# A change to a kernel

A Trainium2 kernel in raw Bass. Each change is traced through the code before it is run; then its result is given, and at the end why.

## The inputs

The reference program's inputs, by name, type and shape:

~~~text
L0_attn_x: float32 [2, 1024, 512]
L0_attn_wq: float32 [512, 512]
L0_attn_bq: float32 [512]
L0_attn_wk: float32 [512, 512]
L0_attn_bk: float32 [512]
L0_attn_wv: float32 [512, 512]
L0_attn_bv: float32 [512]
L0_attn_wo: float32 [512, 512]
L0_attn_bo: float32 [512]
L0_ffn_W_router: float32 [512, 8]
L0_ffn_W_gate: float32 [512, 1376]
L0_ffn_W_up: float32 [512, 1376]
L0_ffn_W_down: float32 [1376, 512]
L0_ffn_sA_gate: float32 [512, 8]
L0_ffn_sB_gate: float32 [8, 1376]
L0_ffn_sA_up: float32 [512, 8]
L0_ffn_sB_up: float32 [8, 1376]
L0_ffn_sA_down: float32 [1376, 8]
L0_ffn_sB_down: float32 [8, 512]
L0_ffn_A_gate: float32 [8, 512, 8]
L0_ffn_B_gate: float32 [8, 8, 1376]
L0_ffn_A_up: float32 [8, 512, 8]
L0_ffn_B_up: float32 [8, 8, 1376]
L0_ffn_A_down: float32 [8, 1376, 8]
L0_ffn_B_down: float32 [8, 8, 512]
L0_ffn_expert_bias: float32 [8]
~~~

## The kernel

This version passes the check below. Parts that the changes do not touch are left out, as marked.

~~~python
import math
from contextlib import ExitStack
import concourse.bass as bass
from concourse import mybir
ALU = mybir.AluOpType
ACT = mybir.ActivationFunctionType
AXX = mybir.AxisListType.X
F32 = mybir.dt.float32
F32R = mybir.dt.float32r
P = 128
BATCH, SEQ, D = 2, 1024, 512
TOK = BATCH * SEQ
KD = D // P
TILES = TOK // P
TB = SEQ // P
GT = 4
GN = GT * P
GROUPS = TOK // GN
GB = GROUPS // BATCH
HEADS, DK = 16, 32
E, R = 8, 8
TOP_K = 2
ER = E * R
DFF = 1376
FC = -(-DFF // P)
NZ = 2 * ER + 2 * R + E
AUG = P + 1
UPW = 2 * KD * P
UPB = 2 * 2 * P
UPC = UPW + UPB
DNC = D + ER + R
SH = ER
SL = ER + R
SH2 = 96
EPS_LN, EPS = 1e-5, 1e-8
RSCALE = 1.0 / R
ROUTE_STEPS = 10
INPUTS = {
# ... lines 39 to 43 left out
def program(nc, dram, out, scr_hi, scr_lo, scr_z, scr_att):
    ctx = ExitStack()
    with ctx:
        def sem(name):
            return ctx.enter_context(nc.semaphore(name))
        def sb(name, shape, dt=F32):
            return ctx.enter_context(nc.sbuf_tensor(name, shape, dt))
# ... lines 51 to 54 left out
        kvacc = sb("kvacc", [P, BATCH, KD, AUG])
# ... lines 56 to 58 left out
        place = [-(-nc.sbuf_base // 32) * 32]
        def at(name, shape, dt=F32):
            size = 4 * math.prod(shape[1:])
            t = nc.alloc_sbuf_tensor_at(name, shape, dt, offset=place[0])
            place[0] += -(-size // 32) * 32
            assert place[0] <= nc.sbuf_usable_end, (name, place[0])
            return t
        up_at = place[0]
        up_raw = at("up_raw", [P, FC, UPC])
        base = place[0]
        LATE = -(-2 * KD * D // UPC)
        place[0] = up_at + 4 * (FC - LATE) * UPC
# ... lines 71 to 73 left out
        place[0] = base
# ... lines 75 to 82 left out
        m_l_at = place[0]
# ... lines 84 to 87 left out
        qf = at("qf", [P, KD, GN])
        qn_h = at("qn_h", [P, KD, GN], F32R)
        qn_l = at("qn_l", [P, KD, GN], F32R)
# ... lines 91 to 94 left out
        place[0] = m_l_at
        w_raw = at("w_raw", [P, 2, KD, D])
        raw_end = place[0]
        place[0] = end_at
# ... lines 99 to 103 left out
        place[0] = base
# ... lines 105 to 116 left out
        place[0] = raw_end
        kexp = at("kexp", [P, D])
        assert place[0] <= qf_at
        place[0] = qf_at
        kf = at("kf", [P, 2, D])
        vf = at("vf", [P, 2, KD, AUG])
# ... lines 123 to 126 left out
        place[0] = stage2_at
# ... lines 128 to 151 left out
        zst = at("zst", [P, 2, 2, P], F32R)
        zt = at("zt", [P, 2 * 2, P], F32R)
        assert place[0] <= end_at, (place[0], end_at)
        place[0] = base
        x4 = at("x4", [P, 2, 2, KD, GN], F32R)
        assert place[0] <= wq_at
        up_h = at("up_h", [P, 2, UPC], F32R)
        up_l = at("up_l", [P, 2, UPW], F32R)
        assert place[0] <= m_l_at, (place[0], m_l_at)
        dn_h = at("dn_h", [P, 2, DNC], F32R)
        dn_l = at("dn_l", [P, 2, DNC], F32R)
        z4 = at("z4", [P, 2 * 2, GN], F32R)
        silu = at("silu", [P, GN])
        hf = at("hf", [P, GN])
        hid_h = at("hid_h", [P, 2, GN], F32R)
        hid_l = at("hid_l", [P, 2, GN], F32R)
        res = at("res", [P, GT, D])
        zdc = at("zdc", [ER + R, GN])
# ... lines 170 to 173 left out
        bank = [ctx.enter_context(nc.psum_tensor(f"bank{i}", [P, 512], F32)) for i in range(2)]
        pair = ctx.enter_context(nc.psum_tensor("bank23", [P, 2, 512], F32))
        bank += [pair[:, 0, :], pair[:, 1, :]]
        bank += [ctx.enter_context(nc.psum_tensor(f"bank{i}", [P, 512], F32)) for i in range(4, 8)]
# ... lines 178 to 186 left out
        bn_done = sem("bn_done")
        rr_clear = sem("rr_clear")
        dene_done = sem("dene_done")
        late_clear = sem("late_clear")
        wset_h = sem("wset_h")
        wset_l = sem("wset_l")
        cleared = sem("cleared")
        xin_done = [sem("xin_even"), sem("xin_odd")]
        ln_stats = sem("ln_stats")
        ln_rstd = sem("ln_rstd")
        ln_done = sem("ln_done")
        xt_ready = sem("xt_ready")
        xth = sem("xth")
# ... lines 200 to 213 left out
        kvacc_done = sem("kvacc_done")
# ... lines 215 to 230 left out
        up_in = sem("up_in")
# ... lines 232 to 242 left out
        q_ready = sem("q_ready")
        qrelu_done = sem("qrelu_done")
        qmax_done = sem("qmax_done")
        qexp_done = sem("qexp_done")
        q_done = sem("q_done")
# ... lines 248 to 253 left out
        qn_done = sem("qn_done")
        qnh_done = sem("qnh_done")
        qnl_done = sem("qnl_done")
# ... lines 257 to 262 left out
        z4_in = sem("z4_in")
        res_in = sem("res_in")
        uph_done = sem("uph_done")
        upl_done = sem("upl_done")
# ... lines 267 to 269 left out
        u_ready = sem("u_ready")
        silu_done = sem("silu_done")
        h_done = sem("h_done")
        hidh_done = sem("hidh_done")
        hidl_done = sem("hidl_done")
# ... lines 275 to 287 left out
        def wait(eng, s, value):
            if not isinstance(value, int) or value > 0:
                eng.wait_ge(s, value)
        def tiles(eng, body, before={}):
            body(0, 0, 0)
            with eng.Fori(0, TILES // 2 - 2) as p:
                body(2 * p + 1, p, 1)
                body(2 * p + 2, p + 1, 0)
            for t in range(TILES - 3, TILES):
                if t in before:
                    before[t]()
                body(t, t // 2, t % 2)
        def ahead(t, n):
            return not isinstance(t, int) or t + n < TILES
        block = ctx.enter_context(nc.Block())
        @block.sync
        def _(sp):
            def load_x(t, s):
                sp.dma_start(xin[:, s, :], dram["x"][bass.ds(t * P, P), :]).then_inc(xin_done[s], 16)
# ... lines 307 to 314 left out
            def x3_load(g):
                sp.dma_start(x3_h[:].bitcast(F32), scr_hi[:, :, bass.ds(g * GN, GN)]).then_inc(x3_in, 16)
                sp.dma_start(x3_l[:].bitcast(F32), scr_lo[:, :, bass.ds(g * GN, GN)]).then_inc(x3_in, 16)
            def store_z(t):
                sp.wait_ge(zt_done, t + 1)
                sp.dma_start(scr_z[:, :, bass.ds(t * P, P)], zt[:].bitcast(F32)).then_inc(scr_zd, 16)
            def stage1(t, s, more=True):
                if more:
                    sp.wait_ge(ln_done, t + 2)
                    load_x(t + 3, 1 - s)
                sp.wait_ge(xtl, t + 1)
                sp.dma_start(scr_hi[:, :, bass.ds(t * P, P)], xt_h[:, s].bitcast(F32)).then_inc(scr_x[s], 16)
                sp.dma_start(scr_lo[:, :, bass.ds(t * P, P)], xt_l[:, s].bitcast(F32)).then_inc(scr_x[s], 16)
# ... lines 328 to 333 left out
            def load_ffn(c):
                sp.dma_start(up_raw[:, bass.ds(c, 1)], dram["ffn_up"][:, bass.ds(c, 1)]).then_inc(up_in, 16)
                sp.dma_start(dn_raw[:, bass.ds(c, 1)], dram["ffn_dn"][:, bass.ds(c, 1)]).then_inc(dn_in, 16)
# ... lines 337 to 351 left out
            store_z(TILES - 2)
            store_z(TILES - 1)
            def x4_load(g):
                for i, src in enumerate((scr_hi, scr_lo)):
                    sp.dma_start(x4[:, bass.ds(g % 2, 1), i].rearrange("p o k n -> p (o k) n").bitcast(F32),
                                 src[:, :, bass.ds(g * GN, GN)]).then_inc(x4_in, 16)
            def x3r_load(t, s):
                sp.dma_start(x3r[:, s, :], dram["x"][bass.ds(t * P, P), :]).then_inc(x3r_in[s], 16)
            def att_store(g, more):
                for j in range(GT):
                    t = g * GT + j
                    sp.wait_ge(att_done, t + 1)
                    sp.dma_start(scr_att[bass.ds(t * P, P), :], x3r[:, j, :]).then_inc(att_out, 16)
                if more:
                    sp.wait_ge(att_out, 16 * GT * (g + 1))
                    for j in range(GT):
                        x3r_load((g + 1) * GT + j, j)
            sp.wait_ge(q_ready, KD)
            x3_load(1)
            sp.wait_ge(bdn_done, 1)
# ... lines 372 to 377 left out
            with sp.Fori(0, GROUPS - 2) as g:
                sp.wait_ge(q_ready, KD * (g + 2))
                x3_load(g + 2)
                load_ffn(g + FC - GROUPS + 2)
                att_store(g, True)
            sp.wait_ge(q_ready, KD * GROUPS)
            x4_load(0)
            att_store(GROUPS - 2, True)
            att_store(GROUPS - 1, False)
            def z4_load(g):
                sp.dma_start(z4[:].bitcast(F32), scr_z[:, :, bass.ds(g * GN, GN)]).then_inc(z4_in, 16)
            def res_load(g):
                sp.dma_start(res[:], scr_att[bass.ds(g * GN, GN), :].rearrange("(j p) n -> p j n", p=P)).then_inc(res_in, 16)
            def store(g):
                for j in range(GT):
                    sp.wait_ge(o_done, g * GT + j + 1)
                    sp.dma_start(out[bass.ds((g * GT + j) * P, P), :], res[:, j, :]).then_inc(out_done, 16)
            z4_load(0)
            res_load(0)
            with sp.Fori(0, GROUPS - 1) as g:
                sp.wait_ge(u_ready, g * FC + 1)
                sp.wait_ge(x4_in, 32 * (g + 1))
                x4_load(g + 1)
                sp.wait_ge(u_ready, (g + 1) * FC + 1)
                z4_load(g + 1)
                store(g)
                sp.wait_ge(out_done, 16 * GT * (g + 1))
                res_load(g + 1)
            store(GROUPS - 1)
            sp.wait_ge(out_done, 16 * TILES)
        @block.gpsimd
        def _(pool):
            for c, value in ((epsln, EPS_LN), (one, 1.0), (minus, -1.0), (eps, EPS), (lora_rank, float(R))):
                nc.gpsimd.memset(c[:], value)
            nc.gpsimd.memset(mhalf[:], -0.5).then_inc(pool1, 1)
            pool.wait_ge(pool1, 1)
            def rstd_of(t):
                pool.wait_ge(ln_stats, t + 1)
                nc.gpsimd.tensor_tensor(vare[:], mv[:, 1:2], epsln[:], ALU.add).then_inc(pool1, 1)
                pool.wait_ge(pool1, t + 2)
                nc.gpsimd.tensor_tensor(rstd[:], vare[:], mhalf[:], ALU.pow).then_inc(ln_rstd, 1)
            tt = nc.gpsimd.tensor_tensor
            def links(t):
                done = 0
                def link(ins):
                    nonlocal done
                    done += 1
                    ins.then_inc(route_step, 1)
                    pool.wait_ge(route_step, t * ROUTE_STEPS + done)
                return link
            def route(t):
# ... lines 429 to 449 left out
            pool.dma_start(earlier[:].rearrange("p a b -> p (a b)"),
                           dram["earlier"].rearrange("o a b -> o (a b)").to_broadcast([P, E * E])).then_inc(consts_in, 16)
            pool.dma_start(bq_c[:], dram["bq"]).then_inc(consts_in, 16)
            rstd_of(1)
            with pool.Fori(0, TILES - 2) as t:
# ... lines 455 to 458 left out
            def key_sums(g):
                wait(pool, den_ready, g)
                nc.gpsimd.tensor_copy(kcur[:], ksel[:, bass.ds(g // GB, 1)].rearrange("p o k n -> p (o k) n")
                                      ).then_inc(kcur_done, 1)
            def residual(g):
                for j in range(GT):
                    pool.wait_ge(x3r_in[j], 16 * (g + 1))
                    nc.gpsimd.tensor_tensor(x3r[:, j, :], x3r[:, j, :], bo_b[:], ALU.add).then_inc(xbo_done, 1)
            pool.wait_ge(bdn_done, 1)
            pool.wait_ge(ksel_done, BATCH)
            key_sums(0)
            residual(0)
            with pool.Fori(1, GROUPS) as g:
                key_sums(g)
                residual(g)
        @block.scalar
        def _(act):
            def round_to(dst, src):
                return nc.scalar.activation(dst, src, ACT.Copy)
            def shared_cols(st):
                return st[:, :, 1, SH:].rearrange("p a (b c) -> p a b c", c=32)[:, :, :, 0:R]
            def tokens_hi(t, s, uses):
                act.wait_ge(xt_ready, t + 1)
                wait(act, scr_x[s], 32 * uses)
                round_to(xt_h[:, s].rearrange("p k n -> p (k n)"), ps_xt[:]).then_inc(xth, 1)
            def lora_hi(t):
                act.wait_ge(zf_done, t + 1)
                round_to(zst[:, :, :, 0:ER], zf[:].unsqueeze(2).to_broadcast([P, 2, 2, ER]))
                round_to(shared_cols(zst), zs[:].unsqueeze(2).to_broadcast([P, 2, 2, R])).then_inc(zhi_done, 1)
            def lora_out(t):
                act.wait_ge(zt_ready, t + 1)
                act.wait_ge(scr_zd, 16 * (t + 1))
                round_to(zt[:].rearrange("p k n -> p (k n)"), ps_zt[:]).then_inc(zt_done, 1)
# ... lines 492 to 509 left out
            for k in range(KD):
                round_to(wk_h[:, k], w_raw[:, 0, k]).then_inc(wset_h, 1)
                if k == 0:
                    tokens_hi(0, 0, 0)
            act.wait_ge(wv_in, 16)
            round_to(wv_h[:], w_raw[:, 1]).then_inc(wset_h, 1)
            act.wait_ge(a_in, 16)
            round_to(a_h[:], a_raw[:]).then_inc(wset_h, 1)
            act.wait_ge(cleared, 1)
            def before_last_tiles():
                act.wait_ge(s2_in, 96)
                round_to(wo_h[:], w_raw[:, 0]).then_inc(w2_h, 1)
            tiles(act, stage1, {TILES - 3: before_last_tiles})
            def kvt_hi(b):
                act.wait_ge(kvt_ready, b + 1)
                wait(act, m_ready, b * KD)
                round_to(kvt_h[:].rearrange("p k n -> p (k n)"), ps_kvt[:]).then_inc(kvt_h_done, 1)
            def m_hi(b, cs):
                for c in cs:
                    act.wait_ge(m_ready, b * KD + c + 1)
                    round_to(m_h[:, b, c], ps_m[b][c][:]).then_inc(m_h_done, 1)
            kvt_hi(0)
            act.wait_ge(z_ready, TILES)
            for s in range(2):
                act.wait_ge(scr_x[s], 32 * TILES // 2)
            round_to(wq_h[:], w_raw[:, 1]).then_inc(w2_h, 1)
            def queries(g, cs=range(KD)):
                for c in cs:
                    n = g * KD + c
                    act.wait_ge(q_ready, n + 1)
                    wait(act, q_done, n - 1)
                    nc.scalar.activation(qexp[:, c % 2, :], ps_q[c % 2][:], ACT.Relu, scale=-1.0,
                                         bias=nbq[:, c:c + 1]).then_inc(qrelu_done, 1)
                    act.wait_ge(qrelu_done, n + 1)
                    nc.scalar.activation(qexp[:, c % 2, :], qexp[:, c % 2, :], ACT.Exp, scale=-1.0).then_inc(qexp_done, 1)
            def normalised(g):
                act.wait_ge(rden_done, g + 1)
                round_to(rr[0:HEADS, :], den[0:HEADS, :]).then_inc(rr_h, 1)
                if isinstance(g, int):
                    m_hi(1, range(KD))
                wait(act, att_ready, g * GT)
                for c in range(KD):
                    act.wait_ge(qn_done, g * KD + c + 1)
                    round_to(qn_h[:, c, :], qf[:, c, :]).then_inc(qnh_done, 1)
            m_hi(0, (0, 1))
            round_to(hrow[:], hrow_raw[:]).then_inc(w2_h, 1)
            act.wait_ge(nbq_done, 1)
            queries(0, (0,))
            m_hi(0, (2, 3))
            round_to(bdn[:], bdn_raw[:]).then_inc(w2_h, 1)
            kvt_hi(1)
            lora_hi(TILES - 1)
            queries(0, (1,))
            lora_out(TILES - 1)
            queries(0, (2, 3))
            act.wait_ge(rr_clear, 1)
            normalised(0)
            with act.Fori(1, GROUPS) as g:
                queries(g)
                normalised(g)
            def split_up(c, s, through):
                act.wait_ge(u_ready, through + 1)
                round_to(up_h[:, s, :], up_raw[:, bass.ds(c, 1), :].rearrange("p o n -> p (o n)")).then_inc(uph_done, 1)
            def split_dn(c, s, through):
                act.wait_ge(d_done, through + 1)
                round_to(dn_h[:, s, :], dn_raw[:, bass.ds(c, 1), :].rearrange("p o n -> p (o n)")).then_inc(dnh_done, 1)
            def chunk(n, c, s, first=False, last=False, before=None):
                if not last:
                    split_up(c + 1, 1 - s, n)
                split_dn(c, s, n if first else n - 1)
                act.wait_ge(g_ready, n + 1)
                act.wait_ge(h_done, n + 1)
                nc.scalar.activation(silu[:], ps_g[:], ACT.Silu).then_inc(silu_done, 1)
                if before is not None:
                    stack_hi(before)
                act.wait_ge(h_done, n + 2)
                round_to(hid_h[:, s, :], hf[:]).then_inc(hidh_done, 1)
                if last:
                    split_up(0, 0, n + 1)
            def lora_copy(g):
                act.wait_ge(d_done, (g + 1) * FC + 1)
                round_to(zdc[:], ps_zd[0:ER + R, :]).then_inc(zdc_done, 1)
            def stack_hi(g):
                act.wait_ge(zdf_done, g + 1)
                round_to(zdst[:, :, :, 0:ER], zdf[:].unsqueeze(2).to_broadcast([P, GT, 2, ER]))
                round_to(shared_cols(zdst), zds[:].unsqueeze(2).to_broadcast([P, GT, 2, R])).then_inc(zdh_done, 1)
            def stack_out(g):
                act.wait_ge(zdt_ready, g + 1)
                round_to(zdt[:, 0].rearrange("p k n -> p (k n)"), ps_t[:])
                round_to(zdt[:, 1].rearrange("p k n -> p (k n)"), ps_zd[:]).then_inc(zdt_done, 1)
            def group(g, before=None):
                n = g * FC
                if before is not None:
                    lora_copy(before)
                chunk(n, 0, 0, first=True, before=before)
                if before is not None:
                    stack_out(before)
                chunk(n + 1, 1, 1)
                with act.Fori(0, (FC - 3) // 2) as i:
                    chunk(n + 2 * i + 2, 2 * i + 2, 0)
                    chunk(n + 2 * i + 3, 2 * i + 3, 1)
                chunk(n + FC - 1, FC - 1, 0, last=True)
            act.wait_ge(q_ready, GROUPS * KD)
            act.wait_ge(up_in, 16 * FC)
            act.wait_ge(dn_in, 16 * FC)
            split_up(0, 0, 0)
            act.sem_inc(hidh_done, 1)
            act.wait_ge(att_done, TILES)
            nc.scalar.activation(silu[:, 0:1], ident[:, 0:1], ACT.Silu).then_inc(silu_done, 1)
            group(0)
            with act.Fori(1, GROUPS) as g:
                group(g, before=g - 1)
            lora_copy(GROUPS - 1)
            stack_hi(GROUPS - 1)
            stack_out(GROUPS - 1)
        @block.vector
        def _(dve):
            def sub(dst, a, b):
                return nc.vector.tensor_tensor(dst, a, b.bitcast(F32), ALU.subtract)
            def clear():
                nc.vector.memset(kvacc[:], 0.0).then_inc(kvacc_done, 1)
                nc.vector.memset(zst[:].bitcast(F32), 0.0)
                nc.vector.memset(vf[:, :, :, P:AUG], 1.0).then_inc(cleared, 1)
                dve.wait_ge(cleared, 1)
            def stats_of(t, s, uses):
                dve.wait_ge(xin_done[s], 16 * (uses + 1))
                nc.vector.bn_stats(stats[:], xin[:, s, :]).then_inc(bn_done, 1)
                dve.wait_ge(bn_done, t + 1)
                wait(dve, ln_done, t)
                nc.vector.memset(spare[:], 0.0)
                nc.vector.bn_aggr(mv[:], stats[:]).then_inc(ln_stats, 1)
            def normalise(t, s):
                dve.wait_ge(ln_rstd, t + 1)
                wait(dve, xt_ready, t)
                nc.vector.tensor_scalar(xn[:], xin[:, s, :], mv[:, 0:1], rstd[:], ALU.subtract, ALU.mult
                                        ).then_inc(ln_done, 1)
            def tokens_lo(t, s):
                dve.wait_ge(xth, t + 1)
                sub(xt_l[:, s].rearrange("p k n -> p (k n)"), ps_xt[:], xt_h[:, s].rearrange("p k n -> p (k n)")
                    ).then_inc(xtl, 1)
            def key_values(t, pair):
                dve.wait_ge(kv_ready, t + 1)
                acc = kvacc[:, bass.ds(pair // (TB // 2), 1)].rearrange("p o (a b) n -> p (o a) (b n)", b=2)
                nc.vector.tensor_tensor(acc, acc, ps_kv[:, :, 0:2 * AUG], ALU.add).then_inc(kvacc_done, 1)
                dve.wait_ge(kvacc_done, pair + 2)
            def stack_lo(st, zf_, zs_):
                sub(st[:, :, 0, ER:2 * ER], zf_[:], st[:, :, 0, 0:ER])
                return sub(st[:, :, 1, SL:SL + R], zs_[:], st[:, :, 1, SH:SH + R])
            def compare(t):
                dve.wait_ge(rden1_done, t + 1)
                nc.vector.reciprocal(score[:], rden1[:]).then_inc(score_done, 1)
                dve.wait_ge(score_done, 2 * t + 1)
                nc.vector.tensor_tensor(biased[:], score[:], eb_b[:], ALU.add).then_inc(score_done, 1)
                dve.wait_ge(score_done, 2 * t + 2)
                other = biased[:].unsqueeze(1).to_broadcast([P, E, E])
                own = biased[:].unsqueeze(2).to_broadcast([P, E, E])
                nc.vector.tensor_tensor(gt[:], other, own, ALU.is_gt)
                nc.vector.tensor_tensor(eq[:], other, own, ALU.is_equal).then_inc(ahead_done, 1)
            def select(t):
                dve.wait_ge(rank_done, t + 1)
                nc.vector.scalar_tensor_tensor(sel[:], rank[:], float(TOP_K), score[:], ALU.is_lt, ALU.mult
                                               ).then_inc(sel_done, 1)
            def lora_weighted(t):
                dve.wait_ge(route_done, t + 1)
                nc.vector.tensor_scalar(zs[:], zraw[:, 2 * ER:2 * ER + 2 * R].rearrange("p (a r) -> p a r", a=2),
                                        RSCALE, None, ALU.mult)
                weight = wtok[:, bass.ds(t, 1), :].unsqueeze(3).to_broadcast([P, 1, E, R])
                for a in range(2):
                    last = nc.vector.tensor_tensor(
                        zf[:, a:a + 1].rearrange("p a (e r) -> p a e r", e=E),
                        zraw[:, a * ER:(a + 1) * ER].rearrange("p (a e r) -> p a e r", a=1, e=E), weight, ALU.mult)
                last.then_inc(zf_done, 1)
            def lora_lo(t):
                dve.wait_ge(zf_done, t + 1)
                dve.wait_ge(zhi_done, t + 1)
                stack_lo(zst, zf, zs).then_inc(zst_done, 1)
# ... lines 686 to 710 left out
            for k in range(KD):
                dve.wait_ge(wset_h, k + 1)
                sub(wk_l[:, k], w_raw[:, 0, k], wk_h[:, k]).then_inc(wset_l, 1)
                if k == 0:
                    tokens_lo(0, 0)
            stats_of(1, 1, 0)
            normalise(1, 1)
            dve.wait_ge(wset_h, KD + 1)
            sub(wv_l[:], w_raw[:, 1], wv_h[:]).then_inc(wset_l, 1)
            dve.wait_ge(wset_h, KD + 2)
            sub(a_l[:], a_raw[:], a_h[:]).then_inc(wset_l, 1)
            clear()
            dve.wait_ge(consts_in, 96)
            def before_last_tiles():
                dve.wait_ge(w2_h, 1)
                sub(wo_l[:], w_raw[:, 0], wo_h[:]).then_inc(w2_l, 1)
            def heads_of(b):
                for c in range(KD):
                    nc.vector.scalar_tensor_tensor(kvm[:, b, c, :], bv_b[:, c * P:(c + 1) * P], kvacc[:, b, c, P:AUG],
                                                   kvacc[:, b, c, 0:P], ALU.mult, ALU.add).then_inc(kvb_done, 1)
                dve.wait_ge(kvb_done, (b + 1) * KD)
                nc.vector.tensor_tensor(kvm[:, b], kvm[:, b], hmask[:].unsqueeze(1).to_broadcast([P, KD, P]),
                                        ALU.mult).then_inc(kvm_done, 1)
            nc.vector.tensor_scalar(nbq[:], bq_c[:], -1.0, None, ALU.mult).then_inc(nbq_done, 1)
            tiles(dve, stage1, {TILES - 3: before_last_tiles, TILES - 1: lambda: heads_of(0)})
            key_values(TILES - 1, TILES // 2 - 1)
            def kvt_lo(b):
                dve.wait_ge(kvt_h_done, b + 1)
                sub(kvt_l[:].rearrange("p k n -> p (k n)"), ps_kvt[:], kvt_h[:].rearrange("p k n -> p (k n)")
                    ).then_inc(kvt_l_done, 1)
            def m_lo(b, cs):
                for c in cs:
                    dve.wait_ge(m_h_done, b * KD + c + 1)
                    sub(m_l[:, b, c], ps_m[b][c][:], m_h[:, b, c]).then_inc(m_l_done, 1)
            def queries(g, cs=range(KD)):
                for c in cs:
                    n = g * KD + c
                    dve.wait_ge(qrelu_done, n + 1)
                    nc.vector.tensor_scalar(qf[:, c, :], ps_q[c % 2][:], bq_c[:, c:c + 1], 0.0, ALU.add, ALU.max
                                            ).then_inc(qmax_done, 1)
                    dve.wait_ge(qmax_done, n + 1)
                    dve.wait_ge(qexp_done, n + 1)
                    nc.vector.tensor_tensor(qf[:, c, :], qf[:, c, :], qexp[:, c % 2, :], ALU.add).then_inc(q_done, 1)
            def attention(g, js):
                for j in js:
                    t = g * GT + j
                    dve.wait_ge(att_ready, t + 1)
                    dve.wait_ge(xbo_done, t + 1)
                    nc.vector.tensor_tensor(x3r[:, j, :], x3r[:, j, :], ps_att[j % 2][:], ALU.add
                                            ).then_inc(att_done, 1)
            def group(g, first=False):
                if not first:
                    queries(g)
                    attention(g - 1, (0, 1))
                dve.wait_ge(den_ready, g + 1)
                nc.vector.tensor_scalar(den[0:HEADS, :], ps_den[0:HEADS, :], EPS, None, ALU.add).then_inc(dene_done, 1)
                dve.wait_ge(dene_done, g + 1)
                nc.vector.reciprocal(den[0:HEADS, :], den[0:HEADS, :]).then_inc(rden_done, 1)
                dve.wait_ge(rden_done, g + 1)
                dve.wait_ge(rr_h, g + 1)
                sub(rr[DK:DK + HEADS, :], den[0:HEADS, :], rr[0:HEADS, :]).then_inc(rr_done, 1)
                if first:
                    m_lo(1, range(KD))
                    dve.wait_ge(scr_zd, 16 * (TILES + 1))
                else:
                    attention(g - 1, (2, 3))
                def scaled(c):
                    dve.wait_ge(exp_ready, g * KD + c + 1)
                    nc.vector.tensor_tensor(qf[:, c, :], qf[:, c, :], ps_exp[c % 2][:], ALU.mult).then_inc(qn_done, 1)
                scaled(0)
                for c in range(KD):
                    if c + 1 < KD:
                        scaled(c + 1)
                    dve.wait_ge(qn_done, g * KD + c + 1)
                    dve.wait_ge(qnh_done, g * KD + c + 1)
                    sub(qn_l[:, c, :], qf[:, c, :], qn_h[:, c, :]).then_inc(qnl_done, 1)
            kvt_lo(0)
            dve.wait_ge(w2_h, 2)
            sub(wq_l[:], w_raw[:, 1], wq_h[:]).then_inc(w2_l, 1)
            heads_of(1)
            m_lo(0, (0, 1))
            compare(TILES - 1)
# ... lines 793 to 804 left out
            last.then_inc(bdn_done, 1)
            queries(0, (1, 2, 3))
            dve.wait_ge(bdn_done, 1)
            nc.vector.memset(rr[:].bitcast(F32), 0.0).then_inc(rr_clear, 1)
            dve.wait_ge(rr_clear, 1)
            group(0, first=True)
            with dve.Fori(1, GROUPS) as g:
                group(g)
            dve.sem_inc(h_done, 1)
            dve.sem_inc(hidl_done, 1)
            def split_up(c, s, nth):
                raw = up_raw[:, bass.ds(c, 1), :].rearrange("p o n -> p (o n)")
                dve.wait_ge(uph_done, nth)
                sub(up_l[:, s, :], raw[:, 0:UPW], up_h[:, s, 0:UPW])
                for r0, r1 in ((0, ER), (SH2, P)):
                    rows = up_h[r0:r1, s, UPW:].rearrange("p (a b n) -> p a b n", a=2, b=2)[:, :, 1]
                    last = sub(rows, raw[r0:r1, UPW:].rearrange("p (a b n) -> p a b n", a=2, b=2)[:, :, 1], rows)
                last.then_inc(upl_done, 1)
            def split_dn(c, s, nth):
                dve.wait_ge(dnh_done, nth)
                sub(dn_l[:, s, :], dn_raw[:, bass.ds(c, 1), :].rearrange("p o n -> p (o n)"), dn_h[:, s, :]
                    ).then_inc(dnl_done, 1)
            def chunk(n, c, s, last=False, due=None):
                if not last:
                    split_up(c + 1, 1 - s, n + 2)
                split_dn(c, s, n + 1)
                if due is not None:
                    due()
                dve.wait_ge(silu_done, n + 2)
                dve.wait_ge(u_ready, n + 2)
                dve.wait_ge(hidl_done, n + 1)
                nc.vector.tensor_tensor(hf[:], ps_u[:], silu[:], ALU.mult).then_inc(h_done, 1)
                dve.wait_ge(h_done, n + 2)
                dve.wait_ge(hidh_done, n + 2)
                sub(hid_l[:, s, :], hf[:], hid_h[:, s, :]).then_inc(hidl_done, 1)
                if last:
                    split_up(0, 0, n + 2)
            def lora_rows(g):
                dve.wait_ge(zdr_ready, g + 1)
                zd = ps_t[:, 0:GT * (ER + R)].rearrange("p (j n) -> p j n", j=GT)
                nc.vector.tensor_scalar(zds[:], zd[:, :, ER:], RSCALE, None, ALU.mult)
                nc.vector.tensor_tensor(zdf[:].rearrange("p j (e r) -> p j e r", e=E),
                                        zd[:, :, 0:ER].rearrange("p j (e r) -> p j e r", e=E),
                                        wtok[:, bass.ds(g * GT, GT), :].unsqueeze(3).to_broadcast([P, GT, E, R]),
                                        ALU.mult).then_inc(zdf_done, 1)
                dve.wait_ge(zdf_done, g + 1)
                dve.wait_ge(zdh_done, g + 1)
                stack_lo(zdst, zdf, zds).then_inc(zdst_done, 1)
            def results(g):
                dve.wait_ge(res_in, 16 * (g + 1))
                for j in range(GT):
                    dve.wait_ge(o_ready, g * GT + j + 1)
                    nc.vector.tensor_tensor(res[:, j, :], res[:, j, :], ps_out[j][:], ALU.add).then_inc(o_done, 1)
            def late_group(g, before=None):
                n = g * FC
                chunk(n, 0, 0, due=None if before is None else lambda: lora_rows(before))
                if before is None:
                    dve.wait_ge(att_out, 16 * TILES)
                    nc.vector.memset(zdst[:].bitcast(F32), 0.0).then_inc(late_clear, 1)
                    dve.wait_ge(late_clear, 1)
                chunk(n + 1, 1, 1, due=None if before is None else lambda: results(before))
                with dve.Fori(0, (FC - 3) // 2) as i:
                    chunk(n + 2 * i + 2, 2 * i + 2, 0)
                    chunk(n + 2 * i + 3, 2 * i + 3, 1)
                chunk(n + FC - 1, FC - 1, 0, last=True)
            dve.wait_ge(q_ready, GROUPS * KD)
            dve.wait_ge(qnl_done, GROUPS * KD)
            split_up(0, 0, 1)
            attention(GROUPS - 1, range(GT))
            dve.wait_ge(att_done, TILES)
            late_group(0)
            with dve.Fori(1, GROUPS) as g:
                late_group(g, before=g - 1)
            lora_rows(GROUPS - 1)
            results(GROUPS - 1)
        @block.tensor
        def _(pe):
            def product(dst, lhs, rhs, start, stop, **kw):
                (lh, ll), (rh, rl) = lhs, rhs
                nc.tensor.matmul(dst, lh, rh, start=start, stop=False, **kw)
                nc.tensor.matmul(dst, lh, rl, start=False, stop=False, **kw)
                return nc.tensor.matmul(dst, ll, rh, start=False, stop=stop, **kw)
            def tile_of(dst, s, wh, wl, by_chunk=False):
                for k in range(KD):
                    if by_chunk:
                        pe.wait_ge(wset_l, k + 1)
                    last = product(dst, (xt_h[:, s, k, :], xt_l[:, s, k, :]), (wh[:, k, :], wl[:, k, :]),
                                   k == 0, k == KD - 1)
                return last
            def transpose_tokens(t):
                pe.wait_ge(ln_done, t + 1)
                wait(pe, xtl, t)
                for k in range(KD):
                    last = nc.tensor.transpose(ps_xt[:, k * P:(k + 1) * P], xn[:, k * P:(k + 1) * P], ident[:])
                last.then_inc(xt_ready, 1)
            def keys_by_values(t, pair, s):
                pe.wait_ge(kf_done, t + 1)
                pe.wait_ge(vf_done, t + 1)
                if s == 0:
                    pe.wait_ge(kvacc_done, pair + 1)
                for c in range(KD):
                    last = nc.tensor.matmul(ps_kv[:, c // 2, (c % 2) * AUG:(c % 2 + 1) * AUG],
                                            kf[:, s, c * P:(c + 1) * P], vf[:, s, c, :],
                                            start=(s == 0 and c % 2 == 0), stop=(s == 1), skip_group_check=True)
                last.then_inc(kv_ready, 1)
            def lora_transposed(t):
                pe.wait_ge(zst_done, t + 1)
                for k in range(4):
                    last = nc.tensor.transpose(ps_zt[:, k * P:(k + 1) * P], zst[:, k // 2, k % 2, :].bitcast(F32), ident[:])
                last.then_inc(zt_ready, 1)
# ... lines 915 to 937 left out
            def kv_transposed(b):
                pe.wait_ge(kvm_done, b + 1)
                wait(pe, kvt_l_done, b)
                for c in range(KD):
                    last = nc.tensor.transpose(ps_kvt[:, c * P:(c + 1) * P], kvm[:, b, c, :], ident[:])
                last.then_inc(kvt_ready, 1)
            def m_of(b, cs):
                pe.wait_ge(kvt_l_done, b + 1)
                pe.wait_ge(w2_l, 1)
                for c in cs:
                    if b == 0:
                        wait(pe, m_l_done, c - 1)
                    product(ps_m[b][c][:], (kvt_h[:, c, :], kvt_l[:, c, :]), (wo_h[:, c, :], wo_l[:, c, :]),
                            True, True).then_inc(m_ready, 1)
            kv_transposed(0)
            keys_by_values(TILES - 1, TILES // 2 - 1, 1)
            def queries(g, cs=range(KD)):
                if 0 in cs:
                    pe.wait_ge(x3_in, 32 * (g + 1))
                for c in cs:
                    wait(pe, qmax_done, g * KD + c - 1)
                    for k in range(KD):
                        cols = slice(c * P, (c + 1) * P)
                        last = product(ps_q[c % 2][:], (wq_h[:, k, cols], wq_l[:, k, cols]), (x3_h[:, k, :], x3_l[:, k, :]),
                                       k == 0, k == KD - 1)
                    last.then_inc(q_ready, 1)
            def denominators(g):
                pe.wait_ge(kcur_done, g + 1)
                pe.wait_ge(q_done, (g + 1) * KD)
                wait(pe, rden_done, g)
                for c in range(KD):
                    last = nc.tensor.matmul(ps_den[0:HEADS, :], kcur[:, c, :], qf[:, c, :], start=(c == 0), stop=(c == KD - 1))
                last.then_inc(den_ready, 1)
            def expand(g, cs):
                pe.wait_ge(rr_done, g + 1)
                for c in cs:
                    wait(pe, qn_done, g * KD + c - 1)
                    nc.tensor.matmul(ps_exp[c % 2][:], hrow[:, c, :], rr[:], start=True, stop=True).then_inc(exp_ready, 1)
            def attention(g, js):
                pe.wait_ge(qnl_done, (g + 1) * KD)
                for j in js:
                    t = g * GT + j
                    if j >= 2:
                        pe.wait_ge(att_done, t - 1)
                    for c in range(KD):
                        rhs = [m[:, bass.ds(g // GB, 1), c, :].rearrange("p o n -> p (o n)") for m in (m_h, m_l)]
                        cols = slice(j * P, (j + 1) * P)
                        last = product(ps_att[j % 2][:], (qn_h[:, c, cols], qn_l[:, c, cols]), rhs, c == 0, c == KD - 1)
                    last.then_inc(att_ready, 1)
# ... lines 987 to 1004 left out
            def group3(g, more=True):
                queries(g, (1, 2, 3))
                attention(g - 1, (0, 1))
                denominators(g)
                attention(g - 1, (2, 3))
                expand(g, (0, 1))
                if more:
                    queries(g + 1, (0,))
                expand(g, (2, 3))
            with pe.Fori(1, GROUPS - 1) as g:
                group3(g)
            group3(GROUPS - 1, more=False)
            attention(GROUPS - 1, range(GT))
            def gate_or_up(g, n, s, a, first=False):
                dst, free, ready = ((ps_g, silu_done, g_ready), (ps_u, h_done, u_ready))[a]
                pe.wait_ge(upl_done, n + 1)
                if first:
                    pe.wait_ge(x4_in, 32 * (g + 1))
                pe.wait_ge(free, n + 1)
                for k in range(KD):
                    cols = slice((a * KD + k) * P, (a * KD + k + 1) * P)
                    rhs = [x4[:, bass.ds(g % 2, 1), i, k, :].rearrange("p o n -> p (o n)") for i in range(2)]
                    product(dst[:], (up_h[:, s, cols], up_l[:, s, cols]), rhs, k == 0, False)
                if first:
                    pe.wait_ge(z4_in, 16 * (g + 1))
                for b in range(2):
                    col = UPW + (a * 2 + b) * P
                    last = nc.tensor.matmul(dst[:], up_h[:, s, col:col + P], z4[:, a * 2 + b, :],
                                            start=False, stop=(b == 1))
                last.then_inc(ready, 1)
            def gate_up(g, n, s):
                gate_or_up(g, n, s, 0)
                gate_or_up(g, n, s, 1)
# ... lines 1038 to 1051 left out
            def lora_rows(g):
                pe.wait_ge(zdc_done, g + 1)
                for j in range(GT):
                    last = nc.tensor.transpose(ps_t[:, j * (ER + R):(j + 1) * (ER + R)], zdc[:, j * P:(j + 1) * P],
                                               ident[0:ER + R, 0:ER + R])
                last.then_inc(zdr_ready, 1)
            def lora_stack(g):
                pe.wait_ge(zdst_done, g + 1)
                for b, dst in enumerate((ps_t, ps_zd)):
                    for j in range(GT):
                        last = nc.tensor.transpose(dst[:, j * P:(j + 1) * P], zdst[:, j, b, :].bitcast(F32), ident[:])
                last.then_inc(zdt_ready, 1)
            def lora_add(g):
                pe.wait_ge(zdt_done, g + 1)
                for j in range(GT):
                    for b in range(2):
                        last = nc.tensor.matmul(ps_out[j][:], zdt[:, b, j, :], bdn[:, b, :], start=False, stop=(b == 1),
                                                skip_group_check=True)
                    last.then_inc(o_ready, 1)
            def group(g, before=None):
                n = g * FC
                gate_or_up(g, n, 0, 0, first=True)
                if before is None:
                    pe.wait_ge(att_done, TILES)
                else:
                    lora_rows(before)
                gate_or_up(g, n, 0, 1)
                if before is not None:
                    lora_stack(before)
                gate_or_up(g, n + 1, 1, 0)
                if before is not None:
                    lora_add(before)
                gate_or_up(g, n + 1, 1, 1)
                down(g, n, 0, first=True)
                with pe.Fori(0, (FC - 3) // 2) as i:
                    gate_up(g, n + 2 * i + 2, 0)
                    down(g, n + 2 * i + 1, 1)
                    gate_up(g, n + 2 * i + 3, 1)
                    down(g, n + 2 * i + 2, 0)
                gate_up(g, n + FC - 1, 0)
                down(g, n + FC - 2, 1)
                down(g, n + FC - 1, 0, last=True)
# ... lines 1094 to 1099 left out
def kernel(**inputs):
# ... lines 1101 to 1106 left out
    def chunked(w):
        return np.ascontiguousarray(w.reshape(-1, P, w.shape[1]).transpose(1, 0, 2))
    def padded(w, rows, cols):
        full = np.zeros((rows, cols), f32)
        full[:w.shape[0], :w.shape[1]] = w
        return full
    def experts_in(a):
        return a.transpose(1, 0, 2).reshape(a.shape[1], ER)
    def experts_out(b):
        return b.reshape(ER, b.shape[2])
    def blocks(b, shared):
        full = np.zeros((P, 2, b.shape[1]), f32)
        full[0:ER, 0] = full[ER:2 * ER, 0] = full[0:ER, 1] = b
        full[SH:SH + R, 1] = full[SL:SL + R, 1] = full[SH2:SH2 + R, 1] = shared
        return full
# ... lines 1122 to 1153 left out
    for name, shape in INPUTS.items():
        feeds[f"in_{name}"] = np.ascontiguousarray(arrays[name])
        assert feeds[f"in_{name}"].shape == shape
        dram[name] = nc.dram_tensor(f"in_{name}", shape, F32, kind="ExternalInput").ap()
    out = nc.dram_tensor("out_0", (TOK, D), F32, kind="ExternalOutput").ap()
    scr_hi = nc.dram_tensor("scr_hi", (P, KD, TOK), F32, kind="Internal").ap()
    scr_lo = nc.dram_tensor("scr_lo", (P, KD, TOK), F32, kind="Internal").ap()
    scr_z = nc.dram_tensor("scr_z", (P, 4, TOK), F32, kind="Internal").ap()
    scr_att = nc.dram_tensor("scr_att", (TOK, D), F32, kind="Internal").ap()
# ... lines 1163 to 1166 left out
~~~

## The check

Each version is built for the chip and then run in the instruction-level simulator with its race detector on. The run must end, and the outputs must be finite and agree with the reference within bounds. A version can fail by a data race, a semaphore race, a deadlock, NaN or inf, wrong values, a read of memory that it has not written, or a refusal by the build. The simulator fills memory that was never written with NaN and refuses most reads of bytes that still belong to an earlier tile.

## Change 1, to the kernel above

~~~diff
--- before.py
+++ after.py
@@ -158,9 +158,10 @@
         up_h = at("up_h", [P, 2, UPC], F32R)
         up_l = at("up_l", [P, 2, UPW], F32R)
         assert place[0] <= m_l_at, (place[0], m_l_at)
+        z4 = at("z4", [P, 2 * 2, GN], F32R)
+        assert place[0] <= m_l_at + 4 * KD * D
         dn_h = at("dn_h", [P, 2, DNC], F32R)
         dn_l = at("dn_l", [P, 2, DNC], F32R)
-        z4 = at("z4", [P, 2 * 2, GN], F32R)
         silu = at("silu", [P, GN])
         hf = at("hf", [P, GN])
         hid_h = at("hid_h", [P, 2, GN], F32R)
@@ -355,6 +356,8 @@
                 for i, src in enumerate((scr_hi, scr_lo)):
                     sp.dma_start(x4[:, bass.ds(g % 2, 1), i].rearrange("p o k n -> p (o k) n").bitcast(F32),
                                  src[:, :, bass.ds(g * GN, GN)]).then_inc(x4_in, 16)
+            def z4_load(g):
+                sp.dma_start(z4[:].bitcast(F32), scr_z[:, :, bass.ds(g * GN, GN)]).then_inc(z4_in, 16)
             def x3r_load(t, s):
                 sp.dma_start(x3r[:, s, :], dram["x"][bass.ds(t * P, P), :]).then_inc(x3r_in[s], 16)
             def att_store(g, more):
@@ -382,17 +385,15 @@
                 att_store(g, True)
             sp.wait_ge(q_ready, KD * GROUPS)
             x4_load(0)
+            z4_load(0)
             att_store(GROUPS - 2, True)
             att_store(GROUPS - 1, False)
-            def z4_load(g):
-                sp.dma_start(z4[:].bitcast(F32), scr_z[:, :, bass.ds(g * GN, GN)]).then_inc(z4_in, 16)
             def res_load(g):
                 sp.dma_start(res[:], scr_att[bass.ds(g * GN, GN), :].rearrange("(j p) n -> p j n", p=P)).then_inc(res_in, 16)
             def store(g):
                 for j in range(GT):
                     sp.wait_ge(o_done, g * GT + j + 1)
                     sp.dma_start(out[bass.ds((g * GT + j) * P, P), :], res[:, j, :]).then_inc(out_done, 16)
-            z4_load(0)
             res_load(0)
             with sp.Fori(0, GROUPS - 1) as g:
                 sp.wait_ge(u_ready, g * FC + 1)
@@ -409,6 +410,9 @@
         def _(pool):
             for c, value in ((epsln, EPS_LN), (one, 1.0), (minus, -1.0), (eps, EPS), (lora_rank, float(R))):
                 nc.gpsimd.memset(c[:], value)
+            nc.gpsimd.memset(kvacc[:], 0.0)
+            nc.gpsimd.memset(zst[:].bitcast(F32), 0.0)
+            nc.gpsimd.memset(vf[:, :, :, P:AUG], 1.0)
             nc.gpsimd.memset(mhalf[:], -0.5).then_inc(pool1, 1)
             pool.wait_ge(pool1, 1)
             def rstd_of(t):
@@ -466,10 +470,16 @@
                     nc.gpsimd.tensor_tensor(x3r[:, j, :], x3r[:, j, :], bo_b[:], ALU.add).then_inc(xbo_done, 1)
             pool.wait_ge(bdn_done, 1)
             pool.wait_ge(ksel_done, BATCH)
+            def normalised_lo(g):
+                for c in range(KD):
+                    pool.wait_ge(qnh_done, g * KD + c + 1)
+                    tt(qn_l[:, c, :], qf[:, c, :], qn_h[:, c, :].bitcast(F32), ALU.subtract).then_inc(qnl_done, 1)
             key_sums(0)
+            normalised_lo(0)
             residual(0)
             with pool.Fori(1, GROUPS) as g:
                 key_sums(g)
+                normalised_lo(g)
                 residual(g)
         @block.scalar
         def _(act):
@@ -515,7 +525,6 @@
             round_to(wv_h[:], w_raw[:, 1]).then_inc(wset_h, 1)
             act.wait_ge(a_in, 16)
             round_to(a_h[:], a_raw[:]).then_inc(wset_h, 1)
-            act.wait_ge(cleared, 1)
             def before_last_tiles():
                 act.wait_ge(s2_in, 96)
                 round_to(wo_h[:], w_raw[:, 0]).then_inc(w2_h, 1)
@@ -545,12 +554,15 @@
             def normalised(g):
                 act.wait_ge(rden_done, g + 1)
                 round_to(rr[0:HEADS, :], den[0:HEADS, :]).then_inc(rr_h, 1)
-                if isinstance(g, int):
+                if isinstance(g, int) and g == 0:
                     m_hi(1, range(KD))
                 wait(act, att_ready, g * GT)
                 for c in range(KD):
                     act.wait_ge(qn_done, g * KD + c + 1)
                     round_to(qn_h[:, c, :], qf[:, c, :]).then_inc(qnh_done, 1)
+            def split_up(c, s, through):
+                act.wait_ge(u_ready, through + 1)
+                round_to(up_h[:, s, :], up_raw[:, bass.ds(c, 1), :].rearrange("p o n -> p (o n)")).then_inc(uph_done, 1)
             m_hi(0, (0, 1))
             round_to(hrow[:], hrow_raw[:]).then_inc(w2_h, 1)
             act.wait_ge(nbq_done, 1)
@@ -564,12 +576,14 @@
             queries(0, (2, 3))
             act.wait_ge(rr_clear, 1)
             normalised(0)
-            with act.Fori(1, GROUPS) as g:
+            with act.Fori(1, GROUPS - 1) as g:
                 queries(g)
                 normalised(g)
-            def split_up(c, s, through):
-                act.wait_ge(u_ready, through + 1)
-                round_to(up_h[:, s, :], up_raw[:, bass.ds(c, 1), :].rearrange("p o n -> p (o n)")).then_inc(uph_done, 1)
+            queries(GROUPS - 1)
+            act.wait_ge(q_done, GROUPS * KD)
+            act.wait_ge(up_in, 16 * FC)
+            split_up(0, 0, 0)
+            normalised(GROUPS - 1)
             def split_dn(c, s, through):
                 act.wait_ge(d_done, through + 1)
                 round_to(dn_h[:, s, :], dn_raw[:, bass.ds(c, 1), :].rearrange("p o n -> p (o n)")).then_inc(dnh_done, 1)
@@ -609,10 +623,7 @@
                     chunk(n + 2 * i + 2, 2 * i + 2, 0)
                     chunk(n + 2 * i + 3, 2 * i + 3, 1)
                 chunk(n + FC - 1, FC - 1, 0, last=True)
-            act.wait_ge(q_ready, GROUPS * KD)
-            act.wait_ge(up_in, 16 * FC)
             act.wait_ge(dn_in, 16 * FC)
-            split_up(0, 0, 0)
             act.sem_inc(hidh_done, 1)
             act.wait_ge(att_done, TILES)
             nc.scalar.activation(silu[:, 0:1], ident[:, 0:1], ACT.Silu).then_inc(silu_done, 1)
@@ -626,11 +637,6 @@
         def _(dve):
             def sub(dst, a, b):
                 return nc.vector.tensor_tensor(dst, a, b.bitcast(F32), ALU.subtract)
-            def clear():
-                nc.vector.memset(kvacc[:], 0.0).then_inc(kvacc_done, 1)
-                nc.vector.memset(zst[:].bitcast(F32), 0.0)
-                nc.vector.memset(vf[:, :, :, P:AUG], 1.0).then_inc(cleared, 1)
-                dve.wait_ge(cleared, 1)
             def stats_of(t, s, uses):
                 dve.wait_ge(xin_done[s], 16 * (uses + 1))
                 nc.vector.bn_stats(stats[:], xin[:, s, :]).then_inc(bn_done, 1)
@@ -719,7 +725,7 @@
             sub(wv_l[:], w_raw[:, 1], wv_h[:]).then_inc(wset_l, 1)
             dve.wait_ge(wset_h, KD + 2)
             sub(a_l[:], a_raw[:], a_h[:]).then_inc(wset_l, 1)
-            clear()
+            dve.sem_inc(kvacc_done, 1)
             dve.wait_ge(consts_in, 96)
             def before_last_tiles():
                 dve.wait_ge(w2_h, 1)
@@ -758,10 +764,12 @@
                     dve.wait_ge(xbo_done, t + 1)
                     nc.vector.tensor_tensor(x3r[:, j, :], x3r[:, j, :], ps_att[j % 2][:], ALU.add
                                             ).then_inc(att_done, 1)
-            def group(g, first=False):
+            def group(g, first=False, then=None):
                 if not first:
                     queries(g)
                     attention(g - 1, (0, 1))
+                if then is not None:
+                    then()
                 dve.wait_ge(den_ready, g + 1)
                 nc.vector.tensor_scalar(den[0:HEADS, :], ps_den[0:HEADS, :], EPS, None, ALU.add).then_inc(dene_done, 1)
                 dve.wait_ge(dene_done, g + 1)
@@ -777,13 +785,8 @@
                 def scaled(c):
                     dve.wait_ge(exp_ready, g * KD + c + 1)
                     nc.vector.tensor_tensor(qf[:, c, :], qf[:, c, :], ps_exp[c % 2][:], ALU.mult).then_inc(qn_done, 1)
-                scaled(0)
                 for c in range(KD):
-                    if c + 1 < KD:
-                        scaled(c + 1)
-                    dve.wait_ge(qn_done, g * KD + c + 1)
-                    dve.wait_ge(qnh_done, g * KD + c + 1)
-                    sub(qn_l[:, c, :], qf[:, c, :], qn_h[:, c, :]).then_inc(qnl_done, 1)
+                    scaled(c)
             kvt_lo(0)
             dve.wait_ge(w2_h, 2)
             sub(wq_l[:], w_raw[:, 1], wq_h[:]).then_inc(w2_l, 1)
@@ -808,10 +811,8 @@
             nc.vector.memset(rr[:].bitcast(F32), 0.0).then_inc(rr_clear, 1)
             dve.wait_ge(rr_clear, 1)
             group(0, first=True)
-            with dve.Fori(1, GROUPS) as g:
+            with dve.Fori(1, GROUPS - 1) as g:
                 group(g)
-            dve.sem_inc(h_done, 1)
-            dve.sem_inc(hidl_done, 1)
             def split_up(c, s, nth):
                 raw = up_raw[:, bass.ds(c, 1), :].rearrange("p o n -> p (o n)")
                 dve.wait_ge(uph_done, nth)
@@ -867,9 +868,9 @@
                     chunk(n + 2 * i + 2, 2 * i + 2, 0)
                     chunk(n + 2 * i + 3, 2 * i + 3, 1)
                 chunk(n + FC - 1, FC - 1, 0, last=True)
-            dve.wait_ge(q_ready, GROUPS * KD)
-            dve.wait_ge(qnl_done, GROUPS * KD)
-            split_up(0, 0, 1)
+            group(GROUPS - 1, then=lambda: split_up(0, 0, 1))
+            dve.sem_inc(h_done, 1)
+            dve.sem_inc(hidl_done, 1)
             attention(GROUPS - 1, range(GT))
             dve.wait_ge(att_done, TILES)
             late_group(0)
@@ -1014,10 +1015,11 @@
             with pe.Fori(1, GROUPS - 1) as g:
                 group3(g)
             group3(GROUPS - 1, more=False)
-            attention(GROUPS - 1, range(GT))
             def gate_or_up(g, n, s, a, first=False):
+                pe.wait_ge(upl_done, n + 1)
                 dst, free, ready = ((ps_g, silu_done, g_ready), (ps_u, h_done, u_ready))[a]
-                pe.wait_ge(upl_done, n + 1)
+                if isinstance(n, int) and n == 0 and a == 0:
+                    free, n = qn_done, GROUPS * KD - 1
                 if first:
                     pe.wait_ge(x4_in, 32 * (g + 1))
                 pe.wait_ge(free, n + 1)
@@ -1072,6 +1074,7 @@
                 n = g * FC
                 gate_or_up(g, n, 0, 0, first=True)
                 if before is None:
+                    attention(GROUPS - 1, range(GT))
                     pe.wait_ge(att_done, TILES)
                 else:
                     lora_rows(before)
~~~

### Trace

1. The hunks, in order.
- Layout: `z4` (8192 bytes) moves to just after `up_l`, bounded by `m_l_at + 4 * KD * D`. `dn_h` and the buffers after it shift.
- sync: `z4_load(0)` moves ahead of `att_store(GROUPS - 2, True)`.
- gpsimd: three memsets (`kvacc`, `zst`, ones column of `vf`) are added at the start.
- gpsimd: new `normalised_lo(g)` reads `qf` and `qn_h`, writes `qn_l`, increments `qnl_done`, and runs between `key_sums` and `residual`.
- scalar: the wait on `cleared` goes. `m_hi(1)` is limited to g == 0. The last group is peeled, with `split_up(0, 0, 0)` before `normalised(GROUPS - 1)`.
- vector: `clear()` goes and `dve.sem_inc(kvacc_done, 1)` stands in. The `qn_l` subtraction leaves `group`. The last group is peeled with `split_up(0, 0, 1)` before its denominators. The incs of `h_done` and `hidl_done` move after it.
- tensor: `attention(GROUPS - 1)` moves behind the first gate product, whose free wait becomes `qn_done` at 16.

2. `z4` placement. It takes 4·4·512 = 8192 bytes, starts at or below `m_l_at`, and ends within batch 0 of `m_l` (KD·D·4 = 8192 bytes). Does the load at `q_ready` 16 hit live data? GROUPS = 4 and GB = 2, so batch 0 serves attention(0) and attention(1). The tensor queue issues attention(1) in `group3(2)`, before `queries(3, (1, 2, 3))` brings `q_ready` to 16, and the Trainium skill states that matmuls complete in program order. The reads of `m_l` batch 0 are finished. A part below `m_l_at` would share space with buffers in lines 75 to 82, which are left out.

3. `z4_in` supply. The first gate waits `z4_in` 16 before attention(3). The load is now issued before `att_store(3)`, which needs attention(3), so no cycle arises there. `att_store(1, True)` needs `att_done` 8, given by `attention(1)` in vector group 2, before `q_ready` 16 matters.

4. Start-up memsets. Who reads `kvacc`, `zst` and `vf` first? `key_values(0)` needs `kv_ready`, which descends from `ln_done`, from `ln_rstd`, from the gpsimd pow after `pool.wait_ge(pool1, 1)`. That `pool1` increment sits on the last memset; each core works through its queue in order, so its completion covers the three earlier ones. `lora_hi` needs `zf_done`, which descends from `route_done`, further along. `kvacc_done` still gets its one offset. Earlier tenants of the bytes of `vf` and `zst`, and any further wait on `cleared`, would be in left-out lines.

5. Operands of `normalised_lo`. `qn_l`, `qf` and `qn_h` are all SBUF with 128 partitions, so gpsimd may touch them. Its input `qn_h` is covered by `pool.wait_ge(qnh_done, g * KD + c + 1)`. `qf[:, c]` was scaled before `qn_done`, which scalar awaited before `qnh_done`. Is the old `qn_l` still being read? Scalar waits `att_ready` at g·GT before writing `qn_h` of group g, so `qnh_done` carries the end of attention(g-1). That closes the reuse of `qn_l`.

6. The other direction: `qf` has a new reader on gpsimd. Does the next writer of `qf` wait for it? The writer is vector `queries(g)`:
`dve.wait_ge(qrelu_done, n + 1)` then `tensor_scalar(qf[:, c, :], ps_q[c % 2][:], ...)`.
Formerly `sub(qn_l[:, c, :], qf[:, c, :], ...)` ran on vector itself, ahead of these writes on the same queue. Now only semaphores can order them.

7. First trip, g = 0 to g = 1, c = 0. Gpsimd reads `qf[:, 0]` once `qnh_done` is 1 and increments `qnl_done` to 1; for c = 3 it reads after `qnh_done` 4. Vector ends group 0 with `scaled(3)`, enters `group(1)` and writes `qf[:, 0]` at n = 4 after `qrelu_done` 5. Scalar gives `qrelu_done` 5 after `q_ready` 5, `q_done` 3 and its own `normalised(0)`. That covers scalar's reads of `qf`, and says nothing about gpsimd's.

8. Could `q_ready` 5 descend from `qnl_done`? The tensor engine's `queries` waits `x3_in` and `qmax_done` only. `x3_load(1)` waits `q_ready` KD. The printed wait on `qnl_done` is in tensor `attention(g, js)`, and attention(0) is issued in `group3(1)` after `queries(1, (1, 2, 3))`. So `q_ready` 5 to 8 all come before that wait in its queue. Vector's first indirect contact with `qnl_done` is `att_ready` in `attention(0, (0, 1))`, which follows all four chunks of `queries(1)`. Nothing printed on scalar or vector waits `qnl_done` any more.

9. Could gpsimd be ordered by its own side? `kcur_done` is incremented before `normalised_lo`, and `xbo_done` after it, but vector waits `xbo_done` only in `attention`, again after `queries(1)`. No edge exists. The write of `qf[:, 0]` for group 1 and the gpsimd read for group 0 are unordered.

10. Middle trip, g = 1 to 2, and last, g = 2 to 3: n = 8 and n = 12 repeat the shape. `queries(2)` waits `qrelu_done` 9, `queries(3)` waits 13, neither behind `qnl_done` 8 or 12. Each chunk is open. Timing is tight as well: a two-input fp32 operation of 2048 elements takes 4497 ns on gpsimd against 2293 on vector, so gpsimd falls behind while scalar is free to move on to the next relu.

11. The last group. Vector's `then` waits `uph_done` 1, and scalar's `split_up(0, 0, 0)` waits `u_ready` 1. The printed lines show only counted increments from `gate_or_up`; the offset increment is in a left-out line. If it sat after `group3(GROUPS - 1)` on the tensor queue, there would be a cycle through `rr_done` 4: expand(3) would need vector, which would need scalar, which would need `u_ready`. That cannot be settled here, and it would arise only at group 3.

12. First gate product. With n = 0 and a = 0 it waits `upl_done` 1 before the renaming, then `qn_done` 16, so all `ps_exp` reads are over. The later use of `n` is only that wait. Whether `ps_g` shares a bank with a PSUM tile of attention is in left-out lines.

13. Weighing. The unordered pair on `qf`, gpsimd read against the vector write of the next group, follows from printed lines and appears from group 1 on every schedule as a missing edge. It comes before any possible stall at group 3. The forecast is a data race reported on `qf`.

Verdict before the run: it fails with a data race (chance of passing: 4 in 100).

### Result

The version failed with a data race.

~~~text
RaceCondition: Single-core race (core 0)
WRITE(qf_61) without proper synchronization with prior op READ(qf_61) which is Pool instruction #262, but this WRITE is only synchronized with Pool instructions through #261.
Prior Instruction I-665 :  PL TensorTensor wait:S[qnh_done]>=1 out=[dt.float32r@qn_l_63_set:[[2048, 128], [1, 512]]] in=[dt.float32@qf_61_set:[[2048, 128], [1, 512]], dt.float32@qn_h_62_set:[[2048, 128], [1, 512]]] op=AluOpType.subtract  update:S[qnl_done]++1
Current Instruction I-1613 : DVE TensorScalarPtr wait:S[qrelu_done]>=R[DVE_tmp_1610] out=[dt.float32@qf_61_set:[[2048, 128], [1, 512]]] in=[dt.float32@bank0_set:[[512, 128], [1, 512]], dt.float32@bq_c_set:[[4, 128], [1, 1]], 0] op0=AluOpType.add reverse0=False op1=AluOpType.max reverse1=False apply_transpose=False is_tensor_scalar_addr=False is_scalar_tensor_tensor=False is_tensor_tensor_scan=False negate_second_output=False  update:S[qmax_done]++1
~~~

## Trying a fix

Steps 6 to 8 found this fault. Instruction I-665 is Pool's read of `qf` (`qnh_done` >= 1, group 0, chunk 0). I-1613 is Vector's `tensor_scalar` into `qf`, waiting only for `qrelu_done`. Vector `queries` must wait for `qnl_done` at `n - KD + 1`, the previous group's same chunk.

~~~diff
--- before.py
+++ after.py
@@ -753,4 +753,5 @@
                     n = g * KD + c
                     dve.wait_ge(qrelu_done, n + 1)
+                    wait(dve, qnl_done, n - KD + 1)
                     nc.vector.tensor_scalar(qf[:, c, :], ps_q[c % 2][:], bq_c[:, c:c + 1], 0.0, ALU.add, ALU.max
                                             ).then_inc(qmax_done, 1)
~~~

For g = 0 the count is at most 0 and `wait` emits nothing. Later counts run from 1 to 12, each reached once Pool has read that chunk. `normalised_lo(g - 1)` needs `residual(g - 2)` and scalar's previous group, never vector's `queries(g)`, so no cycle arises. What remains is what the race hid: the position of the `u_ready` offset before `split_up(0, 0, 0)`, and tenants of the `up_l` and `z4` bytes. Passing is more likely than not. Chance of passing: 75 in 100.

The patched version failed with a data race.

~~~text
RaceCondition: Single-core race (core 0)
WRITE(silu_126) without proper synchronization with prior op WRITE(silu_126) which is Activation instruction #202, but this WRITE is only synchronized with Activation instructions through #201.
Prior Instruction I-1018 : ACT Activation wait:S[att_done]>=16 out=[dt.float32@silu_126_set:[[512, 128], [1, 1]]] in=[dt.float32@ident_sb_set:[[128, 128], [1, 1]], 0, 1, 0] func=ActivationFunctionType.Silu  update:S[silu_done]++1
Current Instruction I-1025 : ACT Activation wait:S[h_done]>=1 out=[dt.float32@silu_126_set:[[512, 128], [1, 512]]] in=[dt.float32@bank5_set:[[512, 128], [1, 512]], 0, 1, 0] func=ActivationFunctionType.Silu  update:S[silu_done]++1
~~~

### A second try, on top of the first

The race on `qf` is gone, and one it hid now shows. I-1018 is scalar's one-column Silu into `silu[:, 0:1]`, the offset increment of `silu_done`; I-1025 is the first full write of `silu` in `chunk`. Originally the first gate product waited for `silu_done` 1 and then raised `g_ready`, which scalar awaits, so the first write was complete. The change replaced that wait with `qn_done` 16. Chunk 0 now waits for `g_ready` 1 and `h_done` 1, and neither descends from I-1018; queue order alone is not completion. Vector first waits for `silu_done` at 2, too late to help. The repair must order the two writes. Restoring `silu_done` on the gate would stall it behind attention(3), which now follows it; a wait on scalar itself avoids that.

~~~diff
--- before.py
+++ after.py
@@ -628,4 +628,5 @@
             act.wait_ge(att_done, TILES)
             nc.scalar.activation(silu[:, 0:1], ident[:, 0:1], ACT.Silu).then_inc(silu_done, 1)
+            act.wait_ge(silu_done, 1)
             group(0)
             with act.Fori(1, GROUPS) as g:
~~~

Scalar waits for its own increment before `group(0)`, so the full `silu` write follows the one-column write. The wait depends only on `att_done` 16, already reached, and leaves every count unchanged, so it cannot deadlock. The run reached I-1025, so the early `split_up` did not stall. The remaining risk is a later fault in the first group, where the dropped gate wait may have ordered something in left-out lines. Passing is likely. Chance of passing: 82 in 100.

The patched version passed the check.

The run confirms both patches together in the simulator; the patched version was not run on a chip. They cure both races and give up no part of the change. Vector can no longer overwrite a chunk of `qf` that gpsimd still reads. Whether a chip would meet the second race is not shown: both writes stand on scalar's in-order queue, with the roundings of `split_up` and `split_dn` between them, so there the second wait may only state an order that the chip keeps anyway. "would stall it behind attention(3)" is too mild: `silu_done` 1 needs `att_done` 16, which needs attention(3), issued after that gate product, so restoring the wait would deadlock. The first forecast's doubts rested on left-out lines.

## Why change 1 failed

The deciding rule, from the messages and the Trainium skill's architecture page, is that engines are ordered only by semaphores. In the first kernel the subtraction stood on vector's own in-order queue, ahead of the next write of `qf`, and the waits that vector already had covered that pair. Only the gpsimd subtractions increment `qnl_done`, in chunk order, so the patched count covers the read in question. A chip is exposed too: an overtaking write could give `qn_l` what vector has just written into `qf` for the next group, minus the old `qn_h` (not run).

The second fault has its own rule: a wait may carry an order for a third party. When a wait is replaced, every order that descended from it has to be found again. Here the gate's wait on `silu_done` also carried the completion of scalar's one-column write back to scalar, through `g_ready`. The race detector does not take queue order on scalar as the completion of an earlier write.

The trace in hindsight. The forecast was right, and by the true cause. Steps 6 to 9 decided it, step 7 with the exact pair.

Step 1 is false in "`dn_h` and the buffers after it shift": `z4` only moves ahead of `dn_h` and `dn_l`, so those two shift by 8192 bytes, while `silu` and everything after it keep their offsets.

Steps 2, 4, 11 and 12 left doubts to left-out lines. The patched version keeps the `z4` placement, the gpsimd memsets, the early `split_up` and the renamed free wait, so in the simulator none of them fails once the two waits stand. The possible cycle of step 11 does not occur there.

Step 12 asked what `qn_done` protects on the tensor side, and not what the dropped wait on `silu_done` had ordered for scalar. The first run stopped at the race on `qf` and hid this second gap; the run of the first try reported it.

To carry over. When a subtraction or other read moves from the engine that later overwrites its source to another engine, check that the next overwrite is ordered after the moved read, by a wait on that read's semaphore or on one that descends from it, with the count worked out for the first reuse. When a wait is exchanged for another, check also what the old one ordered for other engines.
